# Start-up of both attention layers: constant set-up, a separate semaphore for the rows of ones, the first batch's stack loads shared between two DMA queues, and reordered first-batch work

A Trainium2 kernel in raw Bass, reviewed for correctness before it was run.

## The reference

~~~python
import numpy as np
import jax
import jax.numpy as jnp
def _softmax(x, axis=-1):
    return jax.nn.softmax(x, axis=axis)
def _gelu(x):
    return jax.nn.gelu(x, approximate=True)
def _silu(x):
    return jax.nn.silu(x)
def _sigmoid(x):
    return jax.nn.sigmoid(x)
def _layernorm(x, axis=-1, eps=1e-05):
    m = jnp.mean(x, axis=axis, keepdims=True)
    v = jnp.var(x, axis=axis, keepdims=True)
    return (x - m) / jnp.sqrt(v + eps)
def _scatter_add(tgt, idx, src, axis=0):
    return tgt.at[idx].add(src)
def _segment_sum(src, seg, n):
    return jax.ops.segment_sum(src, seg, n)
kernel_name = 'mk_xattn_seq_d2_seqx_r4_04728d'
def setup_inputs(seed: int=0):
    np.random.seed(seed)
    _w = jnp.asarray
    def _rec_inputs():
        import jax
        import jax.numpy as jnp
        _rk = jax.random.key(seed)
        x = -0.0005146 + 1 * jax.random.normal(jax.random.fold_in(_rk, 1), (16, 256, 512), jnp.float32)
        _lenS = 256 - jax.random.randint(jax.random.fold_in(_rk, 7), (16,), 0, max(1, 256 // 4) + 1, jnp.int32)
        _lenS2 = 256 - jax.random.randint(jax.random.fold_in(_rk, 8), (16,), 0, max(1, 256 // 4) + 1, jnp.int32)
        _ctx_2048P = jax.random.normal(jax.random.fold_in(_rk, 11), (16, 16, 512), jnp.float32)
        _ctx_2048c = jax.random.dirichlet(jax.random.fold_in(_rk, 511), 0.3 * jnp.ones((16,), jnp.float32), (16, 256))
        _ctx_2048t = jnp.einsum('bsk,bkd->bsd', _ctx_2048c, _ctx_2048P)
        _ctx_2048t = _ctx_2048t * jax.lax.rsqrt(jnp.mean(jnp.square(_ctx_2048t)) + 1e-12) * 0.953939
        ctx_2048 = -0.000392918 + 0.999932 * (_ctx_2048t + 0.3 * jax.random.normal(jax.random.fold_in(_rk, 611), (16, 256, 512), jnp.float32))
        _validS = jnp.arange(256)[None, :] < _lenS[:, None]
        _validS2 = jnp.arange(256)[None, :] < _lenS2[:, None]
        _causal = jnp.tril(jnp.ones((256, 256), dtype=bool))
        mask_BxS2_ik0 = jnp.where(jnp.broadcast_to(_validS2[:, :], (16, 256)), 0, 1).astype(jnp.int32)
        mask_BxS2_bf1 = jnp.ones((16, 256), dtype=bool)
        return (x, ctx_2048, mask_BxS2_ik0, mask_BxS2_bf1)
    x, ctx_2048, mask_BxS2_ik0, mask_BxS2_bf1 = _rec_inputs()
    def _L0_xattn_setup():
        import jax, jax.numpy as jnp
        import numpy as np
        B, P, K, H, NH = (4, 512, 64, 512, 16)
        DH = H // NH
        EPS = 1e-06
        def rmsnorm(x, w):
            var = jnp.mean(jnp.square(x), axis=-1, keepdims=True)
            return x * jax.lax.rsqrt(var + EPS) * w
        key = jax.random.key(seed)
        ks = jax.random.split(key, 12)
        s = 0.02
        return {'x': jax.random.normal(ks[0], (B, P, H), jnp.float32), 'latents': jax.random.normal(ks[1], (B, K, H), jnp.float32), 'attention_mask': jax.random.randint(ks[2], (B, P), 0, 2, jnp.int32), 'q_w': s * jax.random.normal(ks[3], (H, H), jnp.float32), 'q_b': jnp.zeros((H,), jnp.float32), 'kv_w': s * jax.random.normal(ks[4], (H, 2 * H), jnp.float32), 'kv_b': jnp.zeros((2 * H,), jnp.float32), 'out_w': s * jax.random.normal(ks[5], (H, H), jnp.float32), 'out_b': jnp.zeros((H,), jnp.float32), 'postnorm_w': jnp.ones((H,), jnp.float32), 'mlp_w1': s * jax.random.normal(ks[6], (H, 4 * H), jnp.float32), 'mlp_b1': jnp.zeros((4 * H,), jnp.float32), 'mlp_w2': s * jax.random.normal(ks[7], (4 * H, H), jnp.float32), 'mlp_b2': jnp.zeros((H,), jnp.float32)}
    _L0_xattn_all = _L0_xattn_setup()
    _L0_xattn_in = {k: v for k, v in _L0_xattn_all.items() if k in ('q_w', 'q_b', 'kv_w', 'kv_b', 'out_w', 'out_b', 'postnorm_w', 'mlp_w1', 'mlp_b1', 'mlp_w2', 'mlp_b2')}
    del _L0_xattn_all
    def _L1_xattn_setup():
        import jax, jax.numpy as jnp
        import numpy as np
        HIDDEN = 512
        HEADS = 16
        HEAD_DIM = HIDDEN // HEADS
        LN_EPS = 1e-05
        GATE_INIT = 0.5
        def _layer_norm(x, gamma, beta):
            mu = jnp.mean(x, axis=-1, keepdims=True)
            var = jnp.mean(jnp.square(x - mu), axis=-1, keepdims=True)
            return (x - mu) * jax.lax.rsqrt(var + LN_EPS) * gamma + beta
        key = jax.random.key(seed)
        ks = jax.random.split(key, 8)
        B, T_TEXT, T_AUDIO = (4, 512, 375)
        s = 0.02
        return {'hidden_states': jax.random.normal(ks[0], (B, T_TEXT, HIDDEN), jnp.float32), 'audio_kv': jax.random.normal(ks[1], (B, T_AUDIO, HIDDEN), jnp.float32), 'audio_attention_mask': jnp.ones((B, T_AUDIO), dtype=bool), 'Wq': jax.random.normal(ks[2], (HIDDEN, HIDDEN), jnp.float32) * s, 'Wk': jax.random.normal(ks[3], (HIDDEN, HIDDEN), jnp.float32) * s, 'Wv': jax.random.normal(ks[4], (HIDDEN, HIDDEN), jnp.float32) * s, 'Wo': jax.random.normal(ks[5], (HIDDEN, HIDDEN), jnp.float32) * s, 'ln_gamma': jnp.ones((HIDDEN,), jnp.float32), 'ln_beta': jnp.zeros((HIDDEN,), jnp.float32), 'gate': jnp.array([GATE_INIT], jnp.float32)}
    _L1_xattn_all = _L1_xattn_setup()
    _L1_xattn_in = {k: v for k, v in _L1_xattn_all.items() if k in ('Wq', 'Wk', 'Wv', 'Wo', 'ln_gamma', 'ln_beta', 'gate')}
    del _L1_xattn_all
    return {'x': x, 'ctx_2048': ctx_2048, 'mask_BxS2_ik0': mask_BxS2_ik0, 'mask_BxS2_bf1': mask_BxS2_bf1, 'L0_xattn_q_w': _L0_xattn_in['q_w'], 'L0_xattn_q_b': _L0_xattn_in['q_b'], 'L0_xattn_kv_w': _L0_xattn_in['kv_w'], 'L0_xattn_kv_b': _L0_xattn_in['kv_b'], 'L0_xattn_out_w': _L0_xattn_in['out_w'], 'L0_xattn_out_b': _L0_xattn_in['out_b'], 'L0_xattn_postnorm_w': _L0_xattn_in['postnorm_w'], 'L0_xattn_mlp_w1': _L0_xattn_in['mlp_w1'], 'L0_xattn_mlp_b1': _L0_xattn_in['mlp_b1'], 'L0_xattn_mlp_w2': _L0_xattn_in['mlp_w2'], 'L0_xattn_mlp_b2': _L0_xattn_in['mlp_b2'], 'L1_xattn_Wq': _L1_xattn_in['Wq'], 'L1_xattn_Wk': _L1_xattn_in['Wk'], 'L1_xattn_Wv': _L1_xattn_in['Wv'], 'L1_xattn_Wo': _L1_xattn_in['Wo'], 'L1_xattn_ln_gamma': _L1_xattn_in['ln_gamma'], 'L1_xattn_ln_beta': _L1_xattn_in['ln_beta'], 'L1_xattn_gate': _L1_xattn_in['gate']}
def reference(x, ctx_2048, mask_BxS2_ik0, mask_BxS2_bf1, L0_xattn_q_w, L0_xattn_q_b, L0_xattn_kv_w, L0_xattn_kv_b, L0_xattn_out_w, L0_xattn_out_b, L0_xattn_postnorm_w, L0_xattn_mlp_w1, L0_xattn_mlp_b1, L0_xattn_mlp_w2, L0_xattn_mlp_b2, L1_xattn_Wq, L1_xattn_Wk, L1_xattn_Wv, L1_xattn_Wo, L1_xattn_ln_gamma, L1_xattn_ln_beta, L1_xattn_gate):
    import jax
    import jax.numpy as jnp
    def _L0_xattn_ref(x, latents, attention_mask, q_w, q_b, kv_w, kv_b, out_w, out_b, postnorm_w, mlp_w1, mlp_b1, mlp_w2, mlp_b2):
        import jax, jax.numpy as jnp
        import numpy as np
        B, P, K, H, NH = (4, 512, 64, 512, 16)
        DH = H // NH
        EPS = 1e-06
        def rmsnorm(x, w):
            var = jnp.mean(jnp.square(x), axis=-1, keepdims=True)
            return x * jax.lax.rsqrt(var + EPS) * w
        b, p, _ = x.shape
        k_len = latents.shape[1]
        residual = latents
        h = jnp.concatenate([x, latents], axis=1)
        q = (latents @ q_w + q_b).reshape(b, k_len, NH, DH)
        kv = (h @ kv_w + kv_b).reshape(b, p + k_len, NH, DH, 2)
        kmat, v = (kv[..., 0], kv[..., 1])
        attn = jnp.einsum('bkhd,bnhd->bhkn', q, kmat) / DH
        full_mask = jnp.concatenate([attention_mask.astype(bool), jnp.ones((b, k_len), bool)], axis=-1)
        attn = jnp.where(full_mask[:, None, None, :], attn, -jnp.inf)
        attn = jax.nn.softmax(attn.astype(jnp.float32), axis=-1).astype(q.dtype)
        attn_out = jnp.einsum('bhkn,bnhd->bkhd', attn, v).reshape(b, k_len, H)
        attn_out = attn_out @ out_w + out_b + residual
        out = rmsnorm(attn_out, postnorm_w)
        out = jax.nn.gelu(out @ mlp_w1 + mlp_b1) @ mlp_w2 + mlp_b2
        return out + residual
    def _L1_xattn_ref(hidden_states, audio_kv, audio_attention_mask, Wq, Wk, Wv, Wo, ln_gamma, ln_beta, gate):
        import jax, jax.numpy as jnp
        import numpy as np
        HIDDEN = 512
        HEADS = 16
        HEAD_DIM = HIDDEN // HEADS
        LN_EPS = 1e-05
        GATE_INIT = 0.5
        def _layer_norm(x, gamma, beta):
            mu = jnp.mean(x, axis=-1, keepdims=True)
            var = jnp.mean(jnp.square(x - mu), axis=-1, keepdims=True)
            return (x - mu) * jax.lax.rsqrt(var + LN_EPS) * gamma + beta
        B, Tt, D = hidden_states.shape
        Ta = audio_kv.shape[1]
        scale = HEAD_DIM ** (-0.5)
        a = _layer_norm(audio_kv, ln_gamma, ln_beta)
        Q = (hidden_states @ Wq.T).reshape(B, Tt, HEADS, HEAD_DIM).transpose(0, 2, 1, 3)
        K = (a @ Wk.T).reshape(B, Ta, HEADS, HEAD_DIM).transpose(0, 2, 1, 3)
        V = (a @ Wv.T).reshape(B, Ta, HEADS, HEAD_DIM).transpose(0, 2, 1, 3)
        scores = jnp.einsum('bhtd,bhsd->bhts', Q, K) * scale
        mask = audio_attention_mask[:, None, None, :]
        scores = jnp.where(mask, scores, jnp.float32(-jnp.inf))
        attn = jax.nn.softmax(scores, axis=-1)
        out = jnp.einsum('bhts,bhsd->bhtd', attn, V)
        out = out.transpose(0, 2, 1, 3).reshape(B, Tt, D)
        out = out @ Wo.T
        return hidden_states + jnp.tanh(gate) * out
    x = _L0_xattn_ref(ctx_2048, x, mask_BxS2_ik0, L0_xattn_q_w, L0_xattn_q_b, L0_xattn_kv_w, L0_xattn_kv_b, L0_xattn_out_w, L0_xattn_out_b, L0_xattn_postnorm_w, L0_xattn_mlp_w1, L0_xattn_mlp_b1, L0_xattn_mlp_w2, L0_xattn_mlp_b2)
    x = _L1_xattn_ref(x, ctx_2048, mask_BxS2_bf1, L1_xattn_Wq, L1_xattn_Wk, L1_xattn_Wv, L1_xattn_Wo, L1_xattn_ln_gamma, L1_xattn_ln_beta, L1_xattn_gate)
    return x
_drawn_inputs = setup_inputs
def setup_inputs(seed=0):
    import zlib
    import numpy as np
    out = dict(_drawn_inputs(seed))
    spreads = {'L0_xattn_q_b': (0.0, 0.8),
     'L0_xattn_kv_b': (0.0, 0.763),
     'L0_xattn_out_b': (0.0, 1.152),
     'L0_xattn_postnorm_w': (1.0, 0.2),
     'L0_xattn_mlp_b1': (0.0, 0.1),
     'L0_xattn_mlp_b2': (0.0, 0.1),
     'L1_xattn_ln_gamma': (1.0, 0.6),
     'L1_xattn_ln_beta': (0.0, 0.8)}
    factors = {'L0_xattn_q_w': 8.0,
     'L0_xattn_kv_w': 8.0,
     'L0_xattn_out_w': 5.05,
     'L1_xattn_Wq': 8.0,
     'L1_xattn_Wk': 8.0}
    for name, (base, spread) in spreads.items():
        noise = np.random.default_rng([zlib.crc32(name.encode()), seed]).standard_normal(out[name].shape)
        drawn = base * np.exp(spread * noise) if base else spread * noise
        out[name] = jnp.asarray(drawn.astype(out[name].dtype))
    for name, factor in factors.items():
        out[name] = (out[name] * factor).astype(out[name].dtype)
    return out
~~~

## The kernel before

This version passed the check below.

Parts that the change does not touch are left out, as marked.

~~~python
import concourse.bass as bass
from concourse import mybir
import itertools
from contextlib import ExitStack
F32 = mybir.dt.float32
F32R = mybir.dt.float32r
ALU = mybir.AluOpType
ACT = mybir.ActivationFunctionType
AXIS_X = mybir.AxisListType.X
P = 128
B = 16
S = 256
D = 512
FB = D // P
HEADS = 16
DH = D // HEADS
HG = P // DH
QT = S // P
HIDDEN = 4 * D
MB = HIDDEN // P
SPLIT = 3
MASK_ROW = SPLIT * DH
SHIFT_ROW = MASK_ROW + 1
ROWS_MAX = SHIFT_ROW
ROWS_ALL = SHIFT_ROW + 2
MASKED = -1.0e30
RMS_EPS = 1e-6
LN_EPS = 1e-5
CHUNK = 512
def at_least(eng, sem, value):
    if not (isinstance(value, int) and value <= 0):
        eng.wait_ge(sem, value)
def f32(ap):
    return ap.bitcast(F32)
# ... lines 35 to 39 left out
def make_identity(pool, ident, done):
    pool.memset(ident[:, :], 0.0).then_inc(done, 1)
    pool.wait_ge(done, 1)
    pool.affine_select(out=ident[:, :], in_=ident[:, :], compare_op=ALU.not_equal, fill=1.0,
                       base=0, pattern=[[-1, P]], channel_multiplier=1).then_inc(done, 1)
def attention_layer(nc, layer, query_src, key_src, mask_src, weights, vectors, residual_src,
                    mask_rows, result, room, given, norm_room, ident, source_stored=None, load_ahead=None):
    first = layer == 0
    KEYS = 2 * S if first else S
    KB = KEYS // P
    KEY_COL = 0 if first else S
    SCALE = 1.0 / DH if first else DH ** -0.5
    STEPS = HEADS * (QT if first else 1)
    RING = 4
    PROBS = 5
    PSTEPS = FB * KB
    NT, NK, NQ = FB, FB, (FB // 2 if first else 0)
    ITEMS = NT + NK + NQ
    HALF = HEADS // 2
    HALVES = 2
    GROUPS = FB // HALVES
    WIDTH = S + KEYS
    Q_COLS, K_COLS = slice(0, S), slice(S, WIDTH)
    Q_HIGH, K_LOW = slice(0, S), slice(S, WIDTH)
    Q_LOW, K_HIGH = slice(WIDTH, WIDTH + S), slice(WIDTH + S, 2 * WIDTH)
    STACK_DMAS = HG * 4 + 1
    INV_ROW = 2 * HALF
    INV_LOW_ROW = INV_ROW + HALF
    SHIFT_ROWS = INV_LOW_ROW + HALF
    PLAIN_V = KB - 2
    MIXED = NT + NK - 1
    SLOT = [("share", 0)] + [("v", t) for t in range(PLAIN_V)] + [("item", k) for k in range(MIXED)]
    SLOTS = len(SLOT)
    RUN = 4
    AHEAD = RING if first else 0
    STEPS_AT_FIRST = [0, 0, 4, 4, 4, 4, 4, 4, 4, 4] if first else [0, 0, 2, 3, 3, 3, 3, 2]
    STEPS_IN_SLOT = [2, 4, 4, 2, 1, 2, 1, 4, 4, 4] if first else [2, 0, 2, 2, 2, 3, 3, 2]
    AFTER_T = SLOT.index(("item", NT))
    V_AHEAD = 1 if first else 2
    TURN_SLOT = AFTER_T
    SQUARE_SLOT, SCALE_SLOT, NORM_SLOT = 1, 3, TURN_SLOT + 1
# ... lines 81 to 88 left out
    with ctx:
        def sb(name, shape, dt=F32):
            return ctx.enter_context(nc.sbuf_tensor(f"l{layer}_{name}", shape, dt))
        def pb(name, shape):
            return ctx.enter_context(nc.psum_tensor(f"l{layer}_{name}", shape, F32))
        def sem(name):
            return given[name] if name in given else ctx.enter_context(nc.semaphore(f"l{layer}_{name}"))
# ... lines 96 to 112 left out
        inv_sum = norm_room[:, :, :]
        spread = sb("spread", [P, GROUPS, P], F32R)
        o_norm = sb("o_norm", [P, 2, S])
        oT = [sb(f"oT_{p}", [P, FB, S], F32R) for p in "hl"]
        rows = sb("rows", [P, QT, D])
        half_power = sb("half_power", [P, 1])
        eps = sb("eps", [P, QT])
        stat = sb("stat", [P, QT, 8])
        if first:
# ... lines 122 to 130 left out
            gate = sb("gate", [P, 1])
            tanh_gate = sb("tanh_gate", [P, 1])
            any_key, any_inv, gate_b = (sb(n, [P, B]) for n in ("any_key", "any_inv", "gate_b"))
            mask_raw = probs[0:B, 0, :].bitcast(mybir.dt.uint8)[:, 0:S]
            mask_tile = probs[0:B, 1, 0:KEYS]
            mask_all = probs[:, PROBS - 1, :].bitcast(mybir.dt.uint8).rearrange("p (b s) -> p b s", b=B)
        item_ps = [pb(f"item_ps{n}", [P, D]) for n in range(2)]
        score_ps = pb("score_ps", [P, 4, 512])
        o_ps = [pb(f"o_ps{n}", [P, D]) for n in range(2)]
        ident_made, const_made = sem("ident_made"), sem("const_made")
        raw_loaded = [sem(f"raw_loaded{n}") for n in range(2)]
        w_turned, w_high, w_low = sem("w_turned"), sem("w_high"), sem("w_low")
        vec_loaded, mask_loaded, mask_made, mask_stored = (
            sem(n) for n in ("vec_loaded", "mask_loaded", "mask_made", "mask_stored"))
        setup_step = sem("setup_step")
        tokens_loaded, item_done, high_done, low_done, part_done = (
            sem(n) for n in ("tokens_loaded", "item_done", "high_done", "low_done", "part_done"))
        v_shared, v_done, v_copied = sem("v_shared"), sem("v_done"), sem("v_copied")
        ln_step, stats_done, ln_rstd_done, ln_scaled, ln_done = (
            sem(n) for n in ("ln_step", "stats_done", "ln_rstd_done", "ln_scaled", "ln_done"))
        stack_loaded = [sem(f"stack_loaded{h}") for h in range(HALVES)]
        scores_done, max_done, sum_done, shift_made, shift_turned, shift_copied = (
            sem(n) for n in ("scores_done", "max_done", "sum_done", "shift_made", "shift_turned", "shift_copied"))
        shift_loaded = [sem(f"shift_loaded{h}") for h in range(2)]
        shift_step, spread_done, inv_copied = sem("shift_step"), sem("spread_done"), sem("inv_copied")
        shifted_done, probs_ready, pv_done = sem("shifted_done"), sem("probs_ready"), sem("pv_done")
        o_norm_done, o_high_done, o_low_done = (
            sem(n) for n in ("o_norm_done", "o_high_done", "o_low_done"))
        out_done, rows_loaded, rows_biased, rows_done = (
            sem(n) for n in ("out_done", "rows_loaded", "rows_biased", "rows_done"))
        mean_sq_done, rstd_step, rstd_done, norm_done, norm_turned, nT_done, stored = (
            sem(n) for n in ("mean_sq_done", "rstd_step", "rstd_done", "norm_done", "norm_turned",
                             "nT_done", "stored"))
        stage = ([probs[:, 0:2, :].rearrange("p a b -> p (a b)"), v[:, :, :].rearrange("p a b -> p (a b)")] if first
# ... lines 165 to 186 left out
        SPLITS = len(split_ops)
        T_ITEMS = [("item", k) for k in range(NT)]
        K_ITEMS = [("item", k) for k in range(NT, NT + NK)]
        Q_ITEMS = [("item", k) for k in range(NT + NK, ITEMS)]
        if first:
            SPLITS_OF_K, SPLITS_OF_Q, SPLITS_OF_V = 2, 5, 5
            FIRST = (T_ITEMS + [("split", n) for n in range(4)] + K_ITEMS[:2] + [("split", 4)] + K_ITEMS[2:] + Q_ITEMS
                     + [("split", 5)])
        else:
            SPLITS_OF_K = SPLITS_OF_Q = 2 * FB
            SPLITS_OF_V = 3 * FB
            FIRST = ([("split", n) for n in range(2 * FB)] + T_ITEMS + K_ITEMS
                     + [("split", n) for n in range(2 * FB, SPLITS)])
        def raw_view(u):
            return stage[u % 2].rearrange("p (f n) -> p f n", f=raw[u].shape[1])
        def steps_of(slot, a):
            at_first = isinstance(a, int) and a == 0
            counts, begun = (STEPS_AT_FIRST, 0) if at_first else (STEPS_IN_SLOT, AHEAD)
            return range(begun + sum(counts[:slot]), begun + sum(counts[:slot + 1]))
        def v_bank(t):
            return item_ps[t][:, :] if t < PLAIN_V else o_ps[t - PLAIN_V][:, :]
        def sums_later(slot):
            kind, n = SLOT[slot]
            return (kind == "item" and n < NT) or (kind == "share" and not first)
        def kind_of(slot, p, a):
            if not 0 <= slot < SLOTS:
                return None, None
            kind, n = SLOT[slot]
            return (kind, n) if (p if kind == "item" else a) is not None else (None, n)
        def vectors_to_load():
            def column(vec):
                return vec.rearrange("(f p) -> p f", p=P)
            if first:
                kvb = vectors["kv_b"].rearrange("(f p two) -> p f two", p=P, two=2)
                return [(bq[:, :], column(vectors["q_b"])), (bk[:, :], kvb[:, :, 0]), (bv[:, :], kvb[:, :, 1]),
                        (post_w[:, :], column(vectors["post_w"])),
                        (bo[:, :], vectors["out_b"].partition_broadcast(P))]
            return [(gamma[:, :], vectors["gamma"].partition_broadcast(P)), (beta[:, :], vectors["beta"].partition_broadcast(P)),
                    (gate[:, :], vectors["gate"].partition_broadcast(P))]
        VECTORS = 5 if first else 3
        CONSTS = 7
        def load_tokens(sp, b):
            sp.dma_start(tokens[:, 0:QT, :], x_view[b]).then_inc(tokens_loaded, 16)
            sp.dma_start(tokens[:, QT:2 * QT, :], c_view[b]).then_inc(tokens_loaded, 16)
        def move_stack(queue, half, j, slots):
            def move(slot, to_cols, src):
                heads = slice(HALF * half + j, HALF * (half + 1), HG)
                queue.dma_start(f32(stack[DH * slot:DH * (slot + 1), heads, to_cols]), f32(src)
                                ).then_inc(stack_loaded[half], 16)
            src = qk[DH * j:DH * (j + 1), GROUPS * half:GROUPS * (half + 1), :]
            if 0 in slots:
                move(0, Q_COLS, src[:, :, Q_HIGH])
# ... lines 239 to 242 left out
                move(2, slice(0, WIDTH), src[:, :, WIDTH:2 * WIDTH])
        def load_stacks(sp, b, half, lows, slots_of):
            sp.dma_start(f32(stack[MASK_ROW:MASK_ROW + 1, HALF * half:HALF * (half + 1), K_COLS]),
                         mask_rows[bass.ds(b, 1), :].rearrange("o (h k) -> o h k", h=1).to_broadcast([1, HALF, KEYS])
                         ).then_inc(stack_loaded[half], 16)
            sp.wait_ge(low_done, lows)
            for j in range(HG):
                move_stack(sp, half, j, slots_of(half, j))
        SLOTS_OF_ACT = {} if first else {HG - 2: (1, 2), HG - 1: (0, 1, 2)}
        def every_slot(half, j):
            return tuple(range(SPLIT))
        def slots_of_sp(half, j):
            behind = SLOTS_OF_ACT.get(j, ()) if half == HALVES - 1 else ()
            return tuple(slot for slot in range(SPLIT) if slot not in behind)
        block = ctx.enter_context(nc.Block())
        @block.sync
        def _(sp):
            def load_raw(u):
                sp.dma_start(raw_view(u), raw[u]).then_inc(raw_loaded[u % 2], 16)
            if first:
                load_tokens(sp, 0)
                sp.wait_ge(tokens_loaded, 32)
                load_raw(0)
                load_raw(1)
            with nc.allow_non_contiguous_dma(reason="per-feature vectors, once"):
                for dst, src in vectors_to_load():
                    sp.dma_start(dst, src).then_inc(vec_loaded, 16)
            sp.dma_start(mask_raw, mask_src).then_inc(mask_loaded, 16)
            if not first:
                sp.dma_start(mask_all, mask_src.partition_broadcast(P)).then_inc(mask_loaded, 16)
            for u in (3, 2) if first else (2, 3):
                sp.wait_ge(w_low if first else w_turned, last_op_of[u - 2] + 1)
                load_raw(u)
            if not first:
                sp.wait_ge(source_stored[0], source_stored[1])
            sp.wait_ge(mask_made, 1)
            sp.dma_start(mask_rows, mask_tile).then_inc(mask_stored, 16)
            sp.wait_ge(mask_stored, 16)
            sp.wait_ge(const_made, CONSTS)
            def iteration(p, a, prev):
                def load_rows():
                    at_least(sp, norm_turned if first else stored, a if first else 16 * a)
                    sp.dma_start(rows[:, :, :], res_view[a]).then_inc(rows_loaded, 16)
                if p is not None and not (isinstance(p, int) and p == B - 1):
                    sp.wait_ge(item_done, ITEMS * p + NT)
                    load_tokens(sp, p + 1)
                def load_shift(half):
                    sp.wait_ge(shift_copied, HALVES * a + half + 1)
                    for part in range(2):
                        sp.dma_start(
                            f32(stack[SHIFT_ROW + part:SHIFT_ROW + part + 1,
                                      HALF * half:HALF * (half + 1), Q_COLS]),
                            f32(shiftT[HALF * part:HALF * (part + 1), half:half + 1, :]),
                        ).then_inc(shift_loaded[half], 16)
                if a is not None:
# ... lines 298 to 304 left out
                if p is None and load_ahead is not None:
                    for half in range(HALVES):
                        sp.wait_ge(stack_loaded[half], 16 * STACK_DMAS * B)
                    sp.wait_ge(stored, 16 * 2)
                    load_ahead(sp)
                if p is not None:
                    for half in range(HALVES):
                        if a is not None:
                            sp.wait_ge(shifted_done, PSTEPS * a + PSTEPS // HALVES * (half + 1))
                        load_stacks(sp, p, half, ITEMS * p + NT + NK + half + 1 if first
                                    else ITEMS * p + NT + GROUPS * (half + 1),
                                    every_slot if a is None else slots_of_sp)
                if a is not None and not first:
                    sp.wait_ge(rows_done, a + 1)
                    sp.dma_start(out_view[a], rows[:, :, :]).then_inc(stored, 16)
            iteration(0, None, None)
            iteration(1, 0, None)
            with sp.Fori(2, B - 1) as i:
                iteration(i, i - 1, i - 2)
            iteration(B - 1, B - 2, B - 3)
            iteration(None, B - 1, B - 2)
            if first:
                sp.wait_ge(nT_done, B)
                sp.dma_start(result[B - 1], nT[:, :, :]).then_inc(stored, 16)
            else:
                sp.wait_ge(stored, 16 * B)
        @block.gpsimd
        def _(pool):
            if first:
                make_identity(pool, ident, ident_made)
                pool.wait_ge(ident_made, 2)
            pool.memset(f32(shiftT[:, :, :]), 0.0).then_inc(const_made, 1)
            pool.memset(f32(spread[:, :, :]), 0.0).then_inc(const_made, 1)
            for n, row in enumerate((INV_ROW, INV_LOW_ROW)):
                pool.wait_ge(const_made, n + 2)
                by_head = spread[:, :, :].rearrange("p g (j d) -> p g j d", j=HG)
                pool.affine_select(out=by_head, in_=f32(by_head), compare_op=ALU.not_equal, fill=1.0, base=-row,
                                   pattern=[[-HG, GROUPS], [-1, HG], [0, DH]], channel_multiplier=1
                                   ).then_inc(const_made, 1)
            pool.wait_ge(const_made, 4)
            pool.memset(half_power[:, :], -0.5).then_inc(const_made, 1)
            pool.wait_ge(const_made, 5)
            pool.memset(eps[:, :], RMS_EPS if first else LN_EPS).then_inc(const_made, 1)
            def ln_rstd(b):
                pool.wait_ge(stats_done, b + 1)
                for t in range(QT):
                    pool.tensor_tensor(stat[:, t, 1:2], stat[:, t, 1:2], eps[:, 0:1], ALU.add).then_inc(rstd_step, 1)
                pool.wait_ge(rstd_step, QT * (b + 1))
                for t in range(QT):
                    n = pool.tensor_tensor(stat[:, t, 2:3], stat[:, t, 1:2], half_power[:, 0:1], ALU.pow)
                n.then_inc(ln_rstd_done, 1)
                pool.wait_ge(ln_step, 2 * (b + 1))
                for t in range(QT):
                    n = pool.tensor_tensor(tokens[:, QT + t, :], tokens[:, QT + t, :], gamma[:, :], ALU.mult)
                n.then_inc(ln_scaled, 1)
                pool.wait_ge(ln_scaled, b + 1)
                for t in range(QT):
                    n = pool.tensor_tensor(tokens[:, QT + t, :], tokens[:, QT + t, :], beta[:, :], ALU.add)
                n.then_inc(ln_done, 1)
            def iteration(p, a):
                if first and a is not None:
                    pool.wait_ge(rows_loaded, 16 * (a + 1))
                    for t in range(QT):
                        n = pool.tensor_tensor(rows[:, t, :], rows[:, t, :], bo[:, :], ALU.add)
                    n.then_inc(rows_biased, 1)
                    pool.wait_ge(mean_sq_done, a + 1)
                    pool.tensor_tensor(stat[:, :, 1], stat[:, :, 0], eps[:, :], ALU.add).then_inc(rstd_step, 1)
                    pool.wait_ge(rstd_step, a + 1)
                    for t in range(QT):
                        n = pool.tensor_tensor(stat[:, t, 2:3], stat[:, t, 1:2], half_power[:, 0:1], ALU.pow)
                    n.then_inc(rstd_done, 1)
                if not first and p is not None and not (isinstance(p, int) and p == B - 1):
                    ln_rstd(p + 1)
            pool.wait_ge(const_made, CONSTS - 1)
            pool.wait_ge(vec_loaded, 16 * VECTORS)
            if not first:
                ln_rstd(0)
                pool.wait_ge(ln_done, 1)
            pool.memset(f32(stack[MASK_ROW:ROWS_ALL, :, :]), 1.0).then_inc(const_made, 1)
            pool.wait_ge(const_made, CONSTS)
            iteration(0, None)
            with pool.Fori(1, B - 1) as i:
                iteration(i, i - 1)
            iteration(B - 1, B - 2)
            iteration(None, B - 1)
        @block.scalar
        def _(act):
            def split_high(n):
# ... lines 393 to 397 left out
                act.activation(high, src, ACT.Copy, scale=scale).then_inc(w_high, 1)
            def vectors_ready():
                act.wait_ge(vec_loaded, 16 * VECTORS)
                if first:
                    act.wait_ge(setup_step, 1)
                else:
                    act.activation(tanh_gate[:, :], gate[:, :], ACT.Tanh).then_inc(setup_step, 1)
            def high(b, k):
                act.wait_ge(item_done, ITEMS * b + k + 1)
                ps, done = item_ps[k % 2], ITEMS * b + k + 1
                if k < NT:
                    if not isinstance(b, int) or b > 0:
                        if k < FB - 1:
                            act.wait_ge(v_shared, (FB - 1) * (b - 1) + k + 1)
# ... lines 412 to 435 left out
            def copy_shift(a, half):
                act.wait_ge(shift_turned, HALVES * a + half + 1)
                at_least(act, shift_loaded[half], 32 * a)
                act.activation(shiftT[0:SHIFT_ROWS, half, :], o_ps[half][0:SHIFT_ROWS, 0:S], ACT.Copy).then_inc(shift_copied, 1)
            def copy_inv(a, half):
                act.wait_ge(spread_done, HALVES * a + half + 1)
                at_least(act, o_norm_done, FB * a)
                if first and half == 0:
# ... lines 444 to 464 left out
            def second_pass_of_two_keys(p, a):
# ... lines 466 to 482 left out
                if p is not None:
                    act.wait_ge(shifted_done, PSTEPS * (a + 1))
                    act.wait_ge(low_done, ITEMS * (p + 1))
                    for j, slots in SLOTS_OF_ACT.items():
                        move_stack(act, HALVES - 1, j, slots)
# ... lines 488 to 520 left out
            def iteration(p, a):
# ... lines 522 to 545 left out
                elif p is not None:
                    for k in range(MIXED, ITEMS):
                        high(p, k)
            for kind, n in FIRST:
                if kind == "split":
                    split_high(n)
                else:
                    if n == NT:
                        vectors_ready()
                    high(0, n)
            iteration(1, 0)
            with act.Fori(2, B) as i:
                iteration(i, i - 1)
            iteration(None, B - 1)
        @block.vector
        def _(dve):
            def make_mask():
                dve.wait_ge(mask_loaded, 16 if first else 32)
                if first:
                    dve.memset(mask_tile[:, 0:S], 0.0)
# ... lines 566 to 570 left out
            def split_low(n):
                _u, src, (high, low), scale = split_ops[n]
                dve.wait_ge(w_high, n + 1)
                dve.scalar_tensor_tensor(low, src, scale, f32(high), ALU.mult, ALU.subtract).then_inc(w_low, 1)
            def vectors_ready():
                dve.wait_ge(vec_loaded, 16 * VECTORS)
                if first:
                    dve.tensor_scalar(bq[:, :], bq[:, :], SCALE, None, ALU.mult).then_inc(setup_step, 1)
                    dve.wait_ge(setup_step, 1)
                    return
                dve.tensor_reduce(any_key[:, :], mask_all, AXIS_X, ALU.max).then_inc(part_done, 1)
                dve.wait_ge(part_done, 1)
# ... lines 583 to 590 left out
            def layer_norm_stats(b):
                dve.wait_ge(tokens_loaded, 32 * (b + 1))
                for t in range(QT):
                    n = dve.bn_stats(ln_stats[:, t, :], tokens[:, QT + t, :])
# ... lines 595 to 600 left out
            def layer_norm(b):
# ... lines 602 to 605 left out
                n.then_inc(ln_step, 1)
            def low(b, k):
                dve.wait_ge(high_done, ITEMS * b + k + 1)
                ps = item_ps[k % 2]
                if k < NT:
# ... lines 611 to 619 left out
                else:
                    for i in range(2):
                        g = 2 * (k - NT - NK) + i
                        n = dve.scalar_tensor_tensor(qk[:, g, Q_LOW], ps[:, S * i:S * (i + 1)], bq[:, g:g + 1],
                                                     f32(qk[:, g, Q_HIGH]), ALU.add, ALU.subtract)
                n.then_inc(low_done, 1)
            def step_max(a, k):
                dve.wait_ge(scores_done, STEPS * a + k + 1)
# ... lines 628 to 634 left out
            def make_shift(a, half):
                dve.wait_ge(sum_done, STEPS * a + STEPS // HALVES * (half + 1))
                heads = slice(HALF * half, HALF * (half + 1))
                src, high = neg_max[:, :, heads], shift[:, half, :, 0:HALF]
                inv_high = shift[:, half, :, INV_ROW:INV_LOW_ROW]
                dve.tensor_copy(high.bitcast(F32R), src).then_inc(shift_step, 1)
                dve.reciprocal(inv_raw[:, :, :], row_sum[:, :, heads]).then_inc(shift_step, 1)
                dve.wait_ge(shift_step, 3 * (HALVES * a + half) + 2)
                dve.tensor_copy(inv_high.bitcast(F32R), inv_raw[:, :, :]).then_inc(shift_step, 1)
                dve.tensor_tensor(shift[:, half, :, HALF:2 * HALF].bitcast(F32R), src, high, ALU.subtract)
                dve.wait_ge(shift_step, 3 * (HALVES * a + half) + 3)
                dve.tensor_tensor(shift[:, half, :, INV_LOW_ROW:SHIFT_ROWS].bitcast(F32R), inv_raw[:, :, :], inv_high,
                                  ALU.subtract).then_inc(shift_made, 1)
# ... lines 648 to 696 left out
            def iteration(p, a, prev):
# ... lines 698 to 726 left out
                if first:
                    if p is not None:
                        low(p, MIXED)
                        low(p, MIXED + 1)
                    normalise(a, 0)
                    o_low(a, 0)
                    if p is not None:
                        low(p, MIXED + 2)
                    normalise(a, 1)
                    o_low(a, 1)
                else:
                    normalise(a, 0)
                    if p is not None:
                        low(p, MIXED)
                    o_low(a, 0)
                    normalise(a, 1)
# ... lines 743 to 746 left out
                        layer_norm(p + 1)
                normalise(a, 2)
                o_low(a, 2)
                normalise(a, 3)
                o_low(a, 3)
                if p is not None:
                    for k in range(AHEAD):
                        step_max(p, k)
                finish(a)
            for kind, n in FIRST:
                if not first and (kind, n) == ("split", 0):
                    layer_norm_stats(0)
                if not first and (kind, n) == ("split", 2):
                    layer_norm(0)
                if not first and (kind, n) == ("split", FB):
                    make_mask()
                if not first and (kind, n) == ("item", NT + 2):
                    layer_norm_stats(1)
                if not first and (kind, n) == ("item", NT + 3):
                    layer_norm(1)
                if kind == "split":
                    split_low(n)
                else:
                    if n == NT:
                        if first:
                            make_mask()
                        vectors_ready()
                    low(0, n)
            iteration(1, 0, None)
            with dve.Fori(2, B - 1) as i:
                iteration(i, i - 1, i - 2)
            iteration(B - 1, B - 2, B - 3)
            iteration(None, B - 1, B - 2)
            if first:
                square_rows(B - 1)
                scale_rows(B - 1)
                for f in range(0, FB, GROUPS):
                    weigh_norm(B - 1, f)
        @block.tensor
        def _(pe):
            pe.wait_ge(ident_made, 2)
            def turn_weights(n):
                u, ps, _parts, _scale = split_ops[n]
# ... lines 790 to 796 left out
            def item(b, a, k, step=None):
# ... lines 798 to 803 left out
                if k < NT:
                    if k == 0:
                        if first:
                            pe.wait_ge(tokens_loaded, 32 * (b + 1))
                        else:
                            pe.wait_ge(ln_done, b + 1)
                            pe.wait_ge(tokens_loaded, 32 * (b + 1))
                    for t in range(2 * QT):
                        n = pe.transpose(ps[:, P * t:P * (t + 1)], tokens[:, t, P * k:P * (k + 1)], ident[:, :])
                else:
# ... lines 814 to 821 left out
                    for i, (weight, o) in enumerate(parts):
                        cols = slice(KEY_COL, KEY_COL + KEYS) if weight is wk else slice(0, S)
                        for f in range(FB):
                            if step is not None and (FB * i + f) % len(parts) == 0:
                                step()
                            if g == 0 and i == 0:
                                pe.wait_ge(low_done, ITEMS * b + f + 1)
                            n = product(pe, ps[:, width * i:width * (i + 1)],
                                        [w[:, f, P * o:P * (o + 1)] for w in weight],
# ... lines 831 to 836 left out
            def v_item(b, t, step):
                at_least(pe, rows_done, b)
                pe.wait_ge(low_done, ITEMS * (b + 1))
                for f in range(FB):
                    step()
                    n = v_passes(b, t, f)
                n.then_inc(v_done, 1)
            def v_ahead(b):
                pe.wait_ge(low_done, ITEMS * (b + 1))
                pe.wait_ge(o_norm_done, FB * b - 1)
                for f in range(V_AHEAD):
                    v_passes(b, PLAIN_V, f)
            def v_share(b, f):
                at_first = isinstance(b, int) and b == 0
                if f == 0:
                    if at_first:
                        pe.wait_ge(low_done, ITEMS)
                    at_least(pe, o_norm_done, FB * b)
                for t in range(PLAIN_V, KB):
# ... lines 856 to 862 left out
            def scores(a, k):
# ... lines 864 to 870 left out
                if h % HALF == 0:
                    pe.wait_ge(stack_loaded[h // HALF], 16 * STACK_DMAS * (a + 1))
                for q in ([k % QT] if first else range(QT)):
                    out = score_ps[:, k % RING, :] if first else score_ps[:, k % RING, S * q:S * (q + 1)]
# ... lines 875 to 877 left out
            def turn_shift(a, half):
                pe.wait_ge(shift_made, HALVES * a + half + 1)
                pe.wait_ge(v_copied, KB * (a + 1))
                at_least(pe, o_norm_done, FB * a)
# ... lines 882 to 884 left out
            def spread_sums(a, half):
                pe.wait_ge(shift_copied, HALVES * a + half + 1)
                if first and half == 0:
                    at_least(pe, nT_done, a)
# ... lines 889 to 906 left out
            def weigh(a, s):
                g, kb = s // KB, s % KB
                pe.wait_ge(probs_ready, PSTEPS * a + s + 1)
                if kb == 0 and g < 2:
                    pe.wait_ge(inv_copied, HALVES * a + g + 1)
                if kb == 0 and g >= 2:
                    pe.wait_ge(o_norm_done, FB * a + g - 1)
# ... lines 914 to 937 left out
            def items_free(p):
                if p is not None:
                    pe.wait_ge(low_done, ITEMS * (p + 1))
            def second_pass_of_two_keys(p, a, run):
                run(0)
# ... lines 943 to 989 left out
            def iteration(p, a, prev):
                for slot in range(SLOTS):
# ... lines 992 to 1008 left out
                    if first and prev is not None and slot == NORM_SLOT:
                        pe.wait_ge(shift_copied, HALVES * a + 1)
                        turn_norm(prev)
                    if a is not None and TURN_SLOT == slot:
# ... lines 1013 to 1047 left out
            pe.wait_ge(w_low, SPLITS_OF_V)
            pe.wait_ge(const_made, CONSTS)
            iteration(1, 0, None)
            with pe.Fori(2, B) as i:
# ... lines 1052 to 1065 left out
def layer1_first_loads(room, given, x, context, wq, wk):
# ... lines 1067 to 1070 left out
    def load_tokens(sp):
        tokens = room[:, 1, :].rearrange("p (t d) -> p t d", t=2 * QT)
        for n, src in enumerate((x, context)):
            sp.dma_start(tokens[:, QT * n:QT * (n + 1), :], src[0].rearrange("(t p) d -> p t d", p=P)
                         ).then_inc(given["tokens_loaded"], 16)
    return load_weights, load_tokens
def mlp(nc, nT, x, w1, b1, w2, b2, x1, room, rows, given, nT_stored, load_weights_ahead, load_tokens_ahead):
    CHUNKS = B * S // CHUNK
    PAIR = CHUNK // S
    TT = CHUNK // P
    LAG = 2
    HBUF = 3
# ... lines 1083 to 1086 left out
    with ctx:
        def sb(name, shape, dt=F32):
            return ctx.enter_context(nc.sbuf_tensor(f"mlp_{name}", shape, dt))
        def sem(name):
            return given[name] if name in given else ctx.enter_context(nc.semaphore(f"mlp_{name}"))
# ... lines 1092 to 1099 left out
        hidden_ps = [ctx.enter_context(nc.psum_tensor(f"mlp_hidden_ps{n}", [P, CHUNK], F32)) for n in range(4)]
        sum_ps = [ctx.enter_context(nc.psum_tensor(f"mlp_sum_ps{n}", [P, D], F32)) for n in range(TT)]
# ... lines 1102 to 1111 left out
        QUARTER = MB // FB
        UNITS = 2 * MB // QUARTER
# ... lines 1114 to 1124 left out
        def _(sp):
# ... lines 1126 to 1140 left out
            with nc.allow_non_contiguous_dma(reason="a per-feature vector, once"):
                sp.dma_start(b1_col[:, :], b1.rearrange("(m p) -> p m", p=P)).then_inc(vec_loaded, 16)
            sp.dma_start(b2_row[:, :], b2.partition_broadcast(P)).then_inc(vec_loaded, 16)
            load_rows(0)
            for u in range(2, UNITS):
# ... lines 1146 to 1157 left out
        def _(pool):
            pool.wait_ge(vec_loaded, 32)
            with pool.Fori(0, CHUNKS) as c:
                pool.wait_ge(rows_loaded, 16 * c + 16)
# ... lines 1162 to 1164 left out
        def _(act):
# ... lines 1166 to 1183 left out
            split_high(1)
            act.wait_ge(vec_loaded, 32)
            for m in range(MB):
                gelu(0, m)
# ... lines 1188 to 1194 left out
        def _(dve):
# ... lines 1196 to 1200 left out
            def norm_low_parts(c):
                for f in range(FB):
                    dve.wait_ge(norm_high, FB * c + f + 1)
                    dve.tensor_tensor(norm_p[1][:, f, :], norm[:, f, :], f32(norm_p[0][:, f, :]), ALU.subtract
                                      ).then_inc(norm_low, 1)
            def low(c, m):
                dve.wait_ge(gelu_done, MB * c + m + 1)
                dve.tensor_tensor(hidden_p[1][:, m % HBUF, :], hidden[:, m % HBUF, :],
# ... lines 1209 to 1263 left out
def build(nc, t, out):
    nT = nc.dram_tensor("norm_transposed", [B, P, FB, S], F32).ap()
    x1 = nc.dram_tensor("layer0_result", [B, S, D], F32).ap()
    mask_rows0 = nc.dram_tensor("mask_rows0", [B, 2 * S], F32).ap()
    mask_rows1 = nc.dram_tensor("mask_rows1", [B, S], F32).ap()
    with ExitStack() as ctx:
        def sem(name):
            return ctx.enter_context(nc.semaphore(name))
        room = ctx.enter_context(nc.sbuf_tensor("room", [P, 3, FB * CHUNK], F32))
        norm_room = ctx.enter_context(nc.sbuf_tensor("norm_room", [P, FB, S], F32))
        ident = ctx.enter_context(nc.sbuf_tensor("ident", [P, P], F32))
# ... lines 1275 to 1286 left out
        rows = ctx.enter_context(nc.sbuf_tensor("rows", [P, CHUNK // P, D], F32))
# ... lines 1288 to 1298 left out
INPUTS = ["x", "ctx_2048", "mask_BxS2_ik0", "mask_BxS2_bf1", "L0_xattn_q_w", "L0_xattn_q_b", "L0_xattn_kv_w",
# ... lines 1300 to 1302 left out
def kernel(**inputs):
# ... lines 1304 to 1308 left out
    for name in INPUTS:
# ... lines 1310 to 1313 left out
        tensors[name] = nc.dram_tensor(f"in_{name}", a.shape, mybir.dt.from_np(a.dtype), kind="ExternalInput").ap()
    out = nc.dram_tensor("out", [B, S, D], F32, kind="ExternalOutput").ap()
# ... lines 1316 to 1319 left out
~~~

## The change

The change shortens the prologue of each attention layer. The ones rows of `stack` get their own semaphore `ones_made`, and in layer 0 GpSimd and VectorE fill half of them each. GpSimd makes `half_power` and `eps` first, so layer 1 can start its layer norm before `spread` and `shiftT` are built. For the first batch some `move_stack` DMAs are issued from the ScalarE queue beside SP's, the first token wait on SP goes away, and VectorE's layer-1 `vectors_ready` runs after the first items.

~~~diff
--- before.py
+++ after.py
@@ -136,9 +136,9 @@
             mask_all = probs[:, PROBS - 1, :].bitcast(mybir.dt.uint8).rearrange("p (b s) -> p b s", b=B)
         item_ps = [pb(f"item_ps{n}", [P, D]) for n in range(2)]
         score_ps = pb("score_ps", [P, 4, 512])
         o_ps = [pb(f"o_ps{n}", [P, D]) for n in range(2)]
-        ident_made, const_made = sem("ident_made"), sem("const_made")
+        ident_made, const_made, ones_made = sem("ident_made"), sem("const_made"), sem("ones_made")
         raw_loaded = [sem(f"raw_loaded{n}") for n in range(2)]
         w_turned, w_high, w_low = sem("w_turned"), sem("w_high"), sem("w_low")
         vec_loaded, mask_loaded, mask_made, mask_stored = (
             sem(n) for n in ("vec_loaded", "mask_loaded", "mask_made", "mask_stored"))
@@ -223,9 +223,10 @@
                         (bo[:, :], vectors["out_b"].partition_broadcast(P))]
             return [(gamma[:, :], vectors["gamma"].partition_broadcast(P)), (beta[:, :], vectors["beta"].partition_broadcast(P)),
                     (gate[:, :], vectors["gate"].partition_broadcast(P))]
         VECTORS = 5 if first else 3
-        CONSTS = 7
+        CONSTS = 6
+        ONES = 2 if first else 1
         def load_tokens(sp, b):
             sp.dma_start(tokens[:, 0:QT, :], x_view[b]).then_inc(tokens_loaded, 16)
             sp.dma_start(tokens[:, QT:2 * QT, :], c_view[b]).then_inc(tokens_loaded, 16)
         def move_stack(queue, half, j, slots):
@@ -248,10 +249,11 @@
             sp.wait_ge(low_done, lows)
             for j in range(HG):
                 move_stack(sp, half, j, slots_of(half, j))
         SLOTS_OF_ACT = {} if first else {HG - 2: (1, 2), HG - 1: (0, 1, 2)}
-        def every_slot(half, j):
-            return tuple(range(SPLIT))
+        FIRST_OF_ACT = [(HG - 2, HG - 1), (HG - 2, HG - 1) if first else ()]
+        def first_slots_of_sp(half, j):
+            return () if j in FIRST_OF_ACT[half] else tuple(range(SPLIT))
         def slots_of_sp(half, j):
             behind = SLOTS_OF_ACT.get(j, ()) if half == HALVES - 1 else ()
             return tuple(slot for slot in range(SPLIT) if slot not in behind)
         block = ctx.enter_context(nc.Block())
@@ -260,9 +262,8 @@
             def load_raw(u):
                 sp.dma_start(raw_view(u), raw[u]).then_inc(raw_loaded[u % 2], 16)
             if first:
                 load_tokens(sp, 0)
-                sp.wait_ge(tokens_loaded, 32)
                 load_raw(0)
                 load_raw(1)
             with nc.allow_non_contiguous_dma(reason="per-feature vectors, once"):
                 for dst, src in vectors_to_load():
@@ -277,9 +278,9 @@
                 sp.wait_ge(source_stored[0], source_stored[1])
             sp.wait_ge(mask_made, 1)
             sp.dma_start(mask_rows, mask_tile).then_inc(mask_stored, 16)
             sp.wait_ge(mask_stored, 16)
-            sp.wait_ge(const_made, CONSTS)
+            sp.wait_ge(ones_made, ONES)
             def iteration(p, a, prev):
                 def load_rows():
                     at_least(sp, norm_turned if first else stored, a if first else 16 * a)
                     sp.dma_start(rows[:, :, :], res_view[a]).then_inc(rows_loaded, 16)
@@ -312,9 +313,9 @@
                         if a is not None:
                             sp.wait_ge(shifted_done, PSTEPS * a + PSTEPS // HALVES * (half + 1))
                         load_stacks(sp, p, half, ITEMS * p + NT + NK + half + 1 if first
                                     else ITEMS * p + NT + GROUPS * (half + 1),
-                                    every_slot if a is None else slots_of_sp)
+                                    first_slots_of_sp if a is None else slots_of_sp)
                 if a is not None and not first:
                     sp.wait_ge(rows_done, a + 1)
                     sp.dma_start(out_view[a], rows[:, :, :]).then_inc(stored, 16)
             iteration(0, None, None)
@@ -332,20 +333,21 @@
         def _(pool):
             if first:
                 make_identity(pool, ident, ident_made)
                 pool.wait_ge(ident_made, 2)
-            pool.memset(f32(shiftT[:, :, :]), 0.0).then_inc(const_made, 1)
-            pool.memset(f32(spread[:, :, :]), 0.0).then_inc(const_made, 1)
-            for n, row in enumerate((INV_ROW, INV_LOW_ROW)):
-                pool.wait_ge(const_made, n + 2)
+            pool.memset(half_power[:, :], -0.5).then_inc(const_made, 1)
+            pool.memset(eps[:, :], RMS_EPS if first else LN_EPS).then_inc(const_made, 1)
+            def make_spread():
+                pool.memset(f32(shiftT[:, :, :]), 0.0).then_inc(const_made, 1)
+                pool.memset(f32(spread[:, :, :]), 0.0).then_inc(const_made, 1)
+                spread_rows()
+            def spread_rows():
                 by_head = spread[:, :, :].rearrange("p g (j d) -> p g j d", j=HG)
-                pool.affine_select(out=by_head, in_=f32(by_head), compare_op=ALU.not_equal, fill=1.0, base=-row,
-                                   pattern=[[-HG, GROUPS], [-1, HG], [0, DH]], channel_multiplier=1
-                                   ).then_inc(const_made, 1)
-            pool.wait_ge(const_made, 4)
-            pool.memset(half_power[:, :], -0.5).then_inc(const_made, 1)
-            pool.wait_ge(const_made, 5)
-            pool.memset(eps[:, :], RMS_EPS if first else LN_EPS).then_inc(const_made, 1)
+                for n, row in enumerate((INV_ROW, INV_LOW_ROW)):
+                    pool.wait_ge(const_made, n + 4)
+                    pool.affine_select(out=by_head, in_=f32(by_head), compare_op=ALU.not_equal, fill=1.0, base=-row,
+                                       pattern=[[-HG, GROUPS], [-1, HG], [0, DH]], channel_multiplier=1
+                                       ).then_inc(const_made, 1)
             def ln_rstd(b):
                 pool.wait_ge(stats_done, b + 1)
                 for t in range(QT):
                     pool.tensor_tensor(stat[:, t, 1:2], stat[:, t, 1:2], eps[:, 0:1], ALU.add).then_inc(rstd_step, 1)
@@ -353,8 +355,10 @@
                 for t in range(QT):
                     n = pool.tensor_tensor(stat[:, t, 2:3], stat[:, t, 1:2], half_power[:, 0:1], ALU.pow)
                 n.then_inc(ln_rstd_done, 1)
                 pool.wait_ge(ln_step, 2 * (b + 1))
+                if isinstance(b, int) and b == 0:
+                    pool.wait_ge(vec_loaded, 16 * VECTORS)
                 for t in range(QT):
                     n = pool.tensor_tensor(tokens[:, QT + t, :], tokens[:, QT + t, :], gamma[:, :], ALU.mult)
                 n.then_inc(ln_scaled, 1)
                 pool.wait_ge(ln_scaled, b + 1)
@@ -374,14 +378,17 @@
                         n = pool.tensor_tensor(stat[:, t, 2:3], stat[:, t, 1:2], half_power[:, 0:1], ALU.pow)
                     n.then_inc(rstd_done, 1)
                 if not first and p is not None and not (isinstance(p, int) and p == B - 1):
                     ln_rstd(p + 1)
-            pool.wait_ge(const_made, CONSTS - 1)
-            pool.wait_ge(vec_loaded, 16 * VECTORS)
-            if not first:
+            if first:
+                make_spread()
+                pool.memset(f32(stack[MASK_ROW:ROWS_ALL, HALF:HEADS, :]), 1.0).then_inc(ones_made, 1)
+                pool.wait_ge(vec_loaded, 16 * VECTORS)
+            else:
+                pool.wait_ge(const_made, 2)
                 ln_rstd(0)
-                pool.wait_ge(ln_done, 1)
-            pool.memset(f32(stack[MASK_ROW:ROWS_ALL, :, :]), 1.0).then_inc(const_made, 1)
+                make_spread()
+                pool.memset(f32(stack[MASK_ROW:ROWS_ALL, :, :]), 1.0).then_inc(ones_made, 1)
             pool.wait_ge(const_made, CONSTS)
             iteration(0, None)
             with pool.Fori(1, B - 1) as i:
                 iteration(i, i - 1)
@@ -552,8 +559,16 @@
                 else:
                     if n == NT:
                         vectors_ready()
                     high(0, n)
+                    if first and n == ITEMS - 1:
+                        for half in range(HALVES):
+                            act.wait_ge(low_done, NT + NK + half + 1)
+                            for j in FIRST_OF_ACT[half]:
+                                move_stack(act, half, j, range(SPLIT))
+                    if not first and n in (NT + 1, NT + 2):
+                        act.wait_ge(low_done, NT + GROUPS)
+                        move_stack(act, 0, FIRST_OF_ACT[0][n - NT - 1], range(SPLIT))
             iteration(1, 0)
             with act.Fori(2, B) as i:
                 iteration(i, i - 1)
             iteration(None, B - 1)
@@ -752,12 +767,14 @@
                 if p is not None:
                     for k in range(AHEAD):
                         step_max(p, k)
                 finish(a)
+            if first:
+                dve.memset(f32(stack[MASK_ROW:ROWS_ALL, 0:HALF, :]), 1.0).then_inc(ones_made, 1)
             for kind, n in FIRST:
                 if not first and (kind, n) == ("split", 0):
                     layer_norm_stats(0)
-                if not first and (kind, n) == ("split", 2):
+                if not first and (kind, n) == ("split", 3):
                     layer_norm(0)
                 if not first and (kind, n) == ("split", FB):
                     make_mask()
                 if not first and (kind, n) == ("item", NT + 2):
@@ -769,10 +786,12 @@
                 else:
                     if n == NT:
                         if first:
                             make_mask()
+                            vectors_ready()
+                    low(0, n)
+                    if not first and n == ITEMS - 1:
                         vectors_ready()
-                    low(0, n)
             iteration(1, 0, None)
             with dve.Fori(2, B - 1) as i:
                 iteration(i, i - 1, i - 2)
             iteration(B - 1, B - 2, B - 3)
~~~

## The check

The check is the build for the chip, then a run in the instruction-level simulator with its race detector on. The run must end, and the outputs must be finite and agree with the reference within bounds. The ways it can end:

A. it passes
B. a data race: two accesses to the same memory (SBUF, PSUM or DRAM) that nothing orders, a PSUM bank conflict among them
C. a semaphore race: a wait that different increments can meet, or an increment or clear that is not ordered with a wait and can change what the wait sees
D. deadlock or hang: instructions wait on each other for ever, whether the build finds the cycle, the simulator stops, or the run times out
E. NaN or inf turns up in an output or on the way
F. wrong values: finite, but they differ from the reference by more than the check allows
G. a read of memory that was never written or still holds another tile's data, or an access out of bounds
H. the build refuses the kernel: no space, an operand or instruction that the hardware rules do not allow, or a check of the builder such as low-precision accumulation
I. the chip stops the program with an error

## The review, before the run

**Rows of ones in `stack`.** In layer 0 GpSimd writes heads `HALF:HEADS` and VectorE writes `0:HALF`, so all 16 heads are covered and the bytes are disjoint. Each adds 1 to `ones_made`, and `ONES` is 2. In layer 1 one memset covers `:`, and `ONES` is 1.
- SP waits `ones_made, ONES` before the mask-row DMA into row 96 and before any shift row.
- TensorE no longer learns of the ones through `const_made`. It reads `stack` only after `stack_loaded[h // HALF]` reaches `16 * STACK_DMAS * (a + 1)`. That total includes SP's mask DMA, issued after the wait, so the order holds transitively.
- The ScalarE DMAs do not wait for `ones_made`. They write rows 0 to 95, the memsets rows 96 to 98.

**`const_made`.** The increments are `half_power` 1, `eps` 2, `shiftT` 3, `spread` 4, and the two selects 5 and 6.
- `spread_rows` waits for 4 and then 5, each being every increment issued so far. `CONSTS = 6` matches.
- Layer 1 waits for 2 before `ln_rstd(0)`, which reads exactly `eps` and `half_power`.
- TensorE still waits for `CONSTS` before `iteration(1, 0, None)`. This orders `spread` before `spread_sums`, and the `shiftT` memset before `copy_shift`, which follows TensorE's `shift_turned`.

**`stack_loaded` counts.** `STACK_DMAS` is 17 per half.
- In both layers half 0 gets 1 mask + 8 (j = 0, 1) from SP + 8 (j = 2, 3) from ScalarE = 17.
- Half 1 splits the same way in layer 0. In layer 1 `FIRST_OF_ACT[1]` is empty and SP issues all 17.
- Later batches use `slots_of_sp` as before. The visible waits ask for whole batches, so two queues cannot satisfy one early.

**`qk` read by the ScalarE DMAs.**
- Layer 0 waits `low_done` ≥ 9 and 10, SP's own values. Layer 1 waits `NT + GROUPS` = 6, which covers groups 0 and 1; items 6 and 7 write groups 2 and 3.
- `low_done` implies `high_done`, so ScalarE's own writes of the high parts are also complete.
- The indices for n = 5 and 6 give j = 2 and 3.

**Deadlock.** Each ScalarE wait sits after the `high` that the awaited `low` needs. `low(0, 5)` has no VectorE work before it that waits for later ScalarE work.
- In layer 1 GpSimd needs `stats_done` (VectorE at split 0), `ln_step` 2 (before split 3) and `vec_loaded`, which SP issues without a prior wait. Then `ones_made` rises, SP loads the tokens of batch 1, and `layer_norm_stats(1)` can run.
- `ln_rstd(1)` comes after the wait for 6, which needs only GpSimd's own work.

**Removed waits.**
- SP's `tokens_loaded, 32` held back `load_raw`, which fills `probs` and `v`, and what follows it on SP. TensorE keeps its own wait. The next token load follows `item_done`, hence that wait.
- The dropped `ln_done, 1` protected nothing that the following memsets touch. The next GpSimd write of `tokens` is ordered through `ln_done`, `item_done`, `tokens_loaded` and `ln_step`.
- Gamma and beta are still covered by the `vec_loaded` wait in `ln_rstd(0)`.

**Late `vectors_ready` in layer 1.** It reads `mask_all`, which lies in `probs[:, PROBS - 1, :]`. ScalarE can overwrite that slot only from its exp passes, which follow `step_max` on VectorE, and that comes later in VectorE's order. `make_mask` has already waited `mask_loaded` ≥ 32. `setup_step` comes from ScalarE at item `NT`, so it is not late. Layer 0 keeps its call before `low(0, NT)`.

**Numerics.** No value or operand changes, only when and where work is issued. The VectorE memset has the same dtype view and start partition 96 as the GpSimd one.

**Least trust.** The early ScalarE stack loads in layer 0 no longer come after SP's `mask_stored` wait. They would be unsafe if layer 0's `mask_tile`, declared in left-out lines, lay in `stack`. Layer 1 keeps its mask in `probs`, and nothing shown suggests otherwise. Second is `part_done`, whose literal wait of 1 assumes that no `low` or layer-norm step increments it earlier. Layer norm has `ln_step`, and the shown tail of `low` increments `low_done`.

Chances: A 0.87, B 0.05, C 0.02, D 0.02, E 0.01, F 0.01, G 0.01, H 0.01, I 0.00.

Forecast: A

## The result

The version failed with a data race.

~~~text
RaceCondition: Serialization hazard (Pool instruction with Q7 core 6 writing SBUF partitions 96-111 then Pool instruction with Q7 core 0 writing SBUF partitions 96-111): the earlier instruction is Pool instruction #13 and engine Pool is only synchronized with Pool instructions through #12 when the current instruction issues; two Q7 cores both reading, or both writing, the same 16 SBUF partitions at the same time can corrupt data and hang the Pool engine (seen on trn2 hardware). Make the Pool engine wait for the earlier instruction's completion before it issues the current one.
Earlier instruction:
I-325 :  PL TensorScalarAffineSelect out=[dt.float32r@l0_spread_set:[[256, 128], [1, 256]]] in=[R[Pool_val_1065353216_326], dt.float32@l0_spread_set:[[256, 128], [1, 256]]] base=-24 pattern=[[-4, 2], [-1, 4], [0, 32]] channel_multiplier=1 compare_op=AluOpType.not_equal fill_value=nan  update:S[l0_const_made]++1
Current instruction:
I-328 :  PL Memset out=[dt.float32@l0_stack_set+1185792:[[12288, 3], [1, 6144]]] mode=Const constant=1065353216  update:S[l0_ones_made]++1
~~~

## The repair

A later version passed the same check. Against the failing version:

~~~diff
--- before.py
+++ after.py
@@ -375,26 +375,29 @@
                     pool.tensor_tensor(stat[:, :, 1], stat[:, :, 0], eps[:, :], ALU.add).then_inc(rstd_step, 1)
                     pool.wait_ge(rstd_step, a + 1)
                     for t in range(QT):
                         n = pool.tensor_tensor(stat[:, t, 2:3], stat[:, t, 1:2], half_power[:, 0:1], ALU.pow)
                     n.then_inc(rstd_done, 1)
                 if not first and p is not None and not (isinstance(p, int) and p == B - 1):
                     ln_rstd(p + 1)
             if first:
                 make_spread()
+                pool.wait_ge(const_made, CONSTS)
                 pool.memset(f32(stack[MASK_ROW:ROWS_ALL, HALF:HEADS, :]), 1.0).then_inc(ones_made, 1)
                 pool.wait_ge(vec_loaded, 16 * VECTORS)
             else:
                 pool.wait_ge(const_made, 2)
                 ln_rstd(0)
+                pool.wait_ge(ln_done, 1)
                 make_spread()
+                pool.wait_ge(const_made, CONSTS)
                 pool.memset(f32(stack[MASK_ROW:ROWS_ALL, :, :]), 1.0).then_inc(ones_made, 1)
-            pool.wait_ge(const_made, CONSTS)
+            pool.wait_ge(ones_made, ONES)
             iteration(0, None)
             with pool.Fori(1, B - 1) as i:
                 iteration(i, i - 1)
             iteration(B - 1, B - 2)
             iteration(None, B - 1)
         @block.scalar
         def _(act):
             def split_high(n):
                 u, src, (high, _low), scale = split_ops[n]
~~~

## Which parts matter

Each of these was run through the same check:

- only the part of the repair at lines 384 to 384 (from `pool.memset(f32(stack[MASK_ROW:ROWS_ALL, HALF:HEADS, :]), 1.0).then_in`) of the failing version: failed with a data race, as before
- only the part of the repair at lines 389 to 391 (from `make_spread()`) of the failing version: failed with a data race, as before

## Why

**The fault.** In layer 0, GpSimd now issues a write that starts at partition 96 directly behind a write over all 128 partitions, with no wait between them.

The lines are the end of `make_spread()` and the next statement:

`pool.memset(f32(stack[MASK_ROW:ROWS_ALL, HALF:HEADS, :]), 1.0).then_inc(ones_made, 1)`

**Matching the message to the code.**
- The earlier instruction has `base=-24`. `INV_LOW_ROW` is 2·8 + 8 = 24, so it is the second `affine_select` in `spread_rows`. It writes `spread` on 128 partitions and raises `const_made`.
- The current instruction is a memset of 3 partitions by 6144 elements at offset 1185792. A row of `stack` is 12288 elements, and 96·12288 + 8·768 = 1185792. That is partition 96, head 8: the layer 0 memset above.

**The waits.** `const_made` receives six increments: `half_power` 1, `eps` 2, `shiftT` 3, `spread` 4, the selects 5 and 6. `spread_rows` waits `n + 4`, so 4 and then 5. The 5 means that the first select is complete. Nothing then waits for 6 before the memset. `pool.wait_ge(const_made, CONSTS)`, which is that 6, stands after it.

**Why it is a hazard though no byte is shared.** `spread` and `stack` are different tensors. The message objects to which Q7 core touches which 16 partitions. The 128-partition select has core 6 on partitions 96-111. The memset that starts at 96 has core 0 on the same group. The cores run independently, so core 0 may begin the memset while core 6 is still writing. The passing version had `pool.wait_ge(const_made, CONSTS - 1)` with `CONSTS = 7`, also 6 and also all earlier constants, in front of its memset. The change dropped it.

**Layer 1.** The same pair stands there: `make_spread()` followed by `pool.memset(f32(stack[MASK_ROW:ROWS_ALL, :, :]), 1.0)`, again with 5 as the last wait.

**The repair.** `pool.wait_ge(const_made, CONSTS)` before each of the two memsets orders each pair. The sixth increment is the second select's own completion, so every core has finished before the memset issues. This is a cure and does not merely silence the check.

The runs fit two sites. The layer 0 wait alone still failed with a data race, and the layer 1 part alone did too. With the layer 1 part alone, the printed layer 0 pair is unchanged. With the layer 0 wait alone, that pair is ordered, so a further race must remain. The layer 1 pair is the evident one, but the tool text of that run is not printed.

**What is not settled.** The second part bundles three edits: `pool.wait_ge(ln_done, 1)`, the wait for 6, and `pool.wait_ge(ones_made, ONES)` in place of the later wait for `CONSTS`. No run separates them.
- `ones_made` keeps GpSimd's later instructions behind the memset. They also seem to be held indirectly: SP waits for `ones_made` before the loads that lead to `rows_loaded` in layer 0 and, through `tokens_loaded` and VectorE, to `stats_done` in layer 1. Whether the checker needs the direct wait was not run.
- `ln_done` orders the last layer-norm adds before `make_spread()`. The memsets of `shiftT` and `spread` are written over `[:, :, :]`, so they start at partition 0 as the adds do. Whether this wait is needed was not run.

The smallest repair the reasoning supports is the two waits for 6 (not run alone). The split stack loads, VectorE's half of the ones, the removed `tokens_loaded` wait on SP and the moved `vectors_ready` are unchanged in the passing version, so they are not the fault.

## On a chip

Yes, it could do harm: the tool message says that two Q7 cores writing the same 16 partitions at once can corrupt data and hang the Pool engine, and that this was seen on trn2 hardware. The Trainium skill's page "GPSIMD Engine Reference" supports the lack of order, since it says consecutive Pool instructions are no barrier between the cores. That core 0 takes partitions 96-111 of the memset comes from the tool message alone. No hardware run of this kernel is shown.

## The review in hindsight

The review looked at the Pool instructions involved and judged them by bytes and by semaphore counts. It closed the memset with "so all 16 heads are covered and the bytes are disjoint". It closed the counter with "`spread_rows` waits for 4 and then 5, each being every increment issued so far. `CONSTS = 6` matches." Those counts are right, but the review did not ask which wait stands between the second select and the memset. The answer is none: the last wait, for 5, stands before the second select, and the wait for 6 comes after the memset.

It was taken for granted that GpSimd's program order suffices for disjoint bytes. Two things spoke against that. The diff deletes `pool.wait_ge(const_made, CONSTS - 1)` in front of a memset that starts at partition 96, while the instructions before it start at partition 0. The GPSIMD page also says that one core may start the next instruction while others are still writing the last one, though it does not say that the start partition decides which core takes which partitions.

The same byte test was applied in "The dropped `ln_done, 1` protected nothing that the following memsets touch." That wait had also stood before the partition-96 memset in layer 1 of the passing version.

## What to carry to other kernels

When GpSimd instructions are reordered or a wait between two of them is dropped, compare their start partitions as well as their bytes. Here a write starting at partition 96 behind a 128-partition write put two Q7 cores on the same 16 partitions, though the tensors differed. For each Pool instruction with an input or output whose start partition differs from that of an earlier Pool instruction that may still be running, where both read, or both write, some of the same 16 partitions, find the wait or explicit drain that shows that earlier instruction complete, and check that it stands before the new instruction and not after it. Check every layer or branch that repeats the pattern, since here repairing either part alone still failed.
